# A change to a kernel

A Trainium2 kernel in raw Bass. Each change is traced through the code before it is run; then its result is given, and at the end why.

## The inputs

The reference program's inputs, by name, type and shape:

~~~text
L0_attn_resid: float32 [2, 1024, 128]
L0_attn_norm_w: float32 [128]
L0_attn_skip_w: float32 [256, 128]
L0_attn_in_w: float32 [256, 128]
L0_attn_conv_w: float32 [256, 1, 4]
L0_attn_conv_b: float32 [256]
L0_attn_Wd1: float32 [64, 256]
L0_attn_Wd2_w: float32 [256, 64]
L0_attn_Wd2_b: float32 [256]
L0_attn_WB: float32 [16, 256]
L0_attn_WC: float32 [16, 256]
L0_attn_A_log: float32 [256, 16]
L0_attn_W_D: float32 [256]
L0_attn_out_w: float32 [128, 256]
L0_ffn_Wqkv: float32 [6, 128, 3072]
L0_ffn_q_scale: float32 [6, 64]
L0_ffn_k_scale: float32 [6, 64]
L0_ffn_Wo: float32 [6, 1024, 128]
L0_ffn_ln_g: float32 [6, 128]
L0_ffn_ln_b: float32 [6, 128]
L0_ffn_W1: float32 [6, 128, 682]
L0_ffn_b1: float32 [6, 682]
L0_ffn_W2: float32 [6, 341, 128]
L0_ffn_b2: float32 [6, 128]
L0_c: float32 [2, 128]
L0_wmod: float32 [128, 768]
~~~

## The kernel

This version passes the check below. Parts that the changes do not touch are left out, as marked.

~~~python
from contextlib import ExitStack
import numpy as np
import concourse.bass as bass
from concourse import mybir
F32 = mybir.dt.float32
BF16 = mybir.dt.bfloat16
ALU = mybir.AluOpType
ACT = mybir.ActivationFunctionType
AX = mybir.AxisListType
P = 128
B, L, D = 2, 1024, 128
T = B * L
TILES = T // P
CH = 512
NCH = T // CH
E, N, DDELTA, DCONV = 256, 16, 64, 4
HALVES = E // P
EPS = 1e-5
DEPTH, HEADS, DH, WIN = 6, 16, 64, 32
INNER = HEADS * DH
PAIRS = HEADS // 2
STEP = 256
PHASE = PAIRS * L // STEP
NSTEPS = PHASE * B * 6
EXP_LN, GELU, SILU = 6, 10, 18
U_WO, U_MEAN, U_DEV, U_VAR, U_INV, U_Z, U_FFN, U_TAB = (6, 8), (7, 9), (8, 10), (10, 12), (11, 13), (12, 14), 16, 20
DI = int(D * 4 * 2 / 3)
MT = [(0, 128), (128, 128), (256, DI - 256)]
PAD = WIN
FAR = 1e30
LN_SCALE = 2.0 ** 16
NVEC = 9
def wait(eng, sem, value):
    if isinstance(value, int) and value <= 0:
        return
    eng.wait_ge(sem, value)
def load_set(nc, act, k):
    act.add_instruction(mybir.InstLoadActFuncSet(name=nc.get_next_instruction_name(), act_func_set_id=k))
def bcast_last(ap, n):
    return ap.unsqueeze(len(ap.shape)).to_broadcast(list(ap.shape) + [n])
def mamba_block(nc, d, keep):
    with ExitStack() as ctx:
        def sb(name, shape, dt=F32):
            return ctx.enter_context(nc.sbuf_tensor(name, shape, dt))
        def sem(name):
            return ctx.enter_context(nc.semaphore(name))
        XT, XRES, XS, MOD, ident, ones, epsc = (keep[k] for k in ("XT", "XRES", "XS", "MOD", "ident", "ones", "epsc"))
        W, QKS, QK4, TC, TS, MASKB, identb = (keep[k] for k in ("W", "QKS", "QK4", "TC", "TS", "MASKB", "identb"))
        ps = keep["ps"]
        H1 = sb("H1", [P, T])
        XN = sb("XN", [P, B, DCONV - 1 + L])
        scr = sb("scr", [P, 10, L])
        XC = sb("XC", [P, HALVES, T])
        DL = sb("DL", [P, HALVES, T])
        U = sb("U", [P, HALVES, T])
        SK = sb("SK", [P, HALVES, T])
        MID = sb("MID", [DDELTA + 2 * N, T])
        w_in = sb("w_in", [P, E])
        w_skip = sb("w_skip", [P, E])
        w_tap = sb("w_tap", [P, DCONV, E])
        w_cat = sb("w_cat", [P, HALVES, DDELTA + 2 * N])
        w_d2 = sb("w_d2", [DDELTA, E])
# ... lines 63 to 70 left out
        BQ = [scr[:, 0, :], scr[:, 1, :], scr[:, 2, :], scr[:, 3, :]]
        DU = [scr[:, 4, :], scr[:, 5, :]]
        HS = [scr[:, 6, :], scr[:, 7, :]]
        HC = [scr[:, 8, :], scr[:, 9, :]]
        AEP = ps[:, 0:2, :].rearrange("p a b -> p (a b)")
        B_rows = nc.dram_tensor("B_rows", (N, T), F32).ap()
        x_in = SK[:].rearrange("p h t -> p (h t)")[:, 0:T].rearrange("p (n m) -> p n m", m=D)
        CEN = U[:, 0, :].rearrange("p (c m) -> p c m", m=CH)
        DEV = U[:, 1, :].rearrange("p (c m) -> p c m", m=CH)
        RST = DL[:, 0, :].rearrange("p (c m) -> p c m", m=CH)
        RMS = DL[:, 1, :].rearrange("p (c m) -> p c m", m=CH)
        SOFT = scr[:, 6:10, :].rearrange("p a (k m) -> p (a k) m", m=CH)
        MASK = scr[:, 4, 0:4 * P]
# ... lines 84 to 104 left out
        xs_ready = sem("xs_ready")
        ld_qks, ld_tab, ld_w0, ld_mask, q4, tabs, s_half = (
            sem("t0_" + k) for k in ("ld_qks", "ld_tab", "ld_w", "ld_mask", "q4", "tabs", "s_half"))
        def chunk(t, c):
            return t[:, c * CH:(c + 1) * CH]
        def modcol(j, b):
            return MOD[:, j, b:b + 1]
        def xn_cols(c, tap=DCONV - 1):
            lo = (c % 2) * CH + tap
            return XN[:, c // 2, lo:lo + CH]
        block = ctx.enter_context(nc.Block())
        @block.sync
        def _(sp):
# ... lines 118 to 129 left out
            def fetch(b, n, k):
                src = B_rows[bass.ds(n, 1), b * L:(b + 1) * L].to_broadcast([P, L])
                sp.dma_start(BQ[k], src).then_inc(b_in[k], 16)
            def spill(b):
                sp.wait_ge(mid, 2 * b + 2)
                half = slice(b * L, (b + 1) * L)
                sp.dma_start(B_rows[:, half], MID[DDELTA:DDELTA + N, half]).then_inc(b_out[b], 16)
# ... lines 137 to 141 left out
            sp.wait_ge(b_out[1], 16)
            sp.dma_start(TC[0][:], d["tcos"]).then_inc(ld_tab, 16)
            sp.dma_start(TS[0][:], d["tsin"]).then_inc(ld_tab, 16)
            for t in range(3):
                sp.dma_start(W[:, :, t, :], d["Wqkv"][0, :, t * INNER:(t + 1) * INNER]
# ... lines 147 to 167 left out
        def _(pe):
            def turn(c):
                pe.wait_ge(ld_x[c], 16)
                wait(pe, s_xt, c - 1)
                for k in range(CH // P):
                    mm = nc.tensor.transpose(ps[:, c % 2, k * P:(k + 1) * P], x_in[:, c * 4 + k, :], ident[:])
                mm.then_inc(s_xtp, 1)
            def mean(c):
                pe.wait_ge(s_xt, c + 1)
                wait(pe, cen, c - 1)
                nc.tensor.matmul(ps[:, 2 + c % 2, :], ones[:], chunk(XT, c), start=True, stop=True).then_inc(mean_ps, 1)
            def var(c):
                pe.wait_ge(sq, c + 1)
                wait(pe, lnv, c)
                nc.tensor.matmul(ps[:, 4, :], ones[:], DEV[:, c, :], start=True, stop=True).then_inc(var_ps, 1)
            def square(c):
                pe.wait_ge(r_sq, c + 1)
                wait(pe, r_ln, c)
                nc.tensor.matmul(ps[:, 5, :], ones[:], DEV[:, c, :], start=True, stop=True).then_inc(r_ps, 1)
            def conv(c, h, bank):
                pe.wait_ge(xn, c + 1)
                for tap in range(DCONV):
                    mm = nc.tensor.matmul(ps[:, bank, :], w_tap[:, tap, h * P:(h + 1) * P], xn_cols(c, tap),
                                          start=(tap == 0), stop=(tap == DCONV - 1))
                mm.then_inc(conv_ps, 1)
            def skips(c, h, bank):
                nc.tensor.matmul(ps[:, bank, :], w_skip[:, h * P:(h + 1) * P], xn_cols(c),
                                 start=True, stop=True).then_inc(skip_ps, 1)
            def cat(c, bank):
                pe.wait_ge(xc, 2 * c + 2)
                for h in range(HALVES):
                    mm = nc.tensor.matmul(ps[0:DDELTA + 2 * N, bank, :], w_cat[:, h, :], chunk(XC[:, h, :], c),
                                          start=(h == 0), stop=(h == HALVES - 1))
                mm.then_inc(cat_ps, 1)
            def rate(c, h, bank):
                pe.wait_ge(mid, c + 1)
                nc.tensor.matmul(ps[:, bank, :], w_d2[:, h * P:(h + 1) * P], MID[0:DDELTA, c * CH:(c + 1) * CH],
                                 start=True, stop=True).then_inc(dl_ps, 1)
# ... lines 206 to 269 left out
            def spread(b, n):
                wait(pe, hc, (b * N + n) * HALVES)
                row = ident[DDELTA:DDELTA + 2 * N, DDELTA + N + n:DDELTA + N + n + 1].to_broadcast([2 * N, P])
                for k in range(2):
                    mm = nc.tensor.matmul(ps[:, 2 + k, :], row,
                                          MID[DDELTA:DDELTA + 2 * N, b * L + k * CH:b * L + (k + 1) * CH],
                                          start=True, stop=True)
                mm.then_inc(c_ps, 1)
            def state(b, n, h, first=False, last=False):
                pe.wait_ge(hc, (b * N + n) * HALVES + h + 1)
                if first:
                    wait(pe, y_d, b * HALVES)
                for k in range(2):
                    mm = nc.tensor.matmul(ps[:, 4 + 2 * h + k, :], ident[:], HC[h][:, k * CH:(k + 1) * CH],
                                          start=first, stop=last, skip_group_check=True)
                mm.then_inc(yacc, 1)
# ... lines 286 to 301 left out
            def out(c):
                pe.wait_ge(y_g, max(4, 2 * c + 2))
                for h in range(HALVES):
                    mm = nc.tensor.matmul(ps[:, c, :], w_out[:, h, :], chunk(XC[:, h, :], c),
                                          start=(h == 0), stop=(h == HALVES - 1))
                mm.then_inc(o_ps, 1)
            def mean2(c):
                pe.wait_ge(x_new, c + 1)
                pe.wait_ge(y_d, B * HALVES)
                nc.tensor.matmul(ps[:, 4 + c, :], ones[:], chunk(XRES, c), start=True, stop=True).then_inc(m2_ps, 1)
            def var2(c):
                pe.wait_ge(sq2, c + 1)
                nc.tensor.matmul(ps[:, c, :], ones[:], DEV[:, c, :], start=True, stop=True).then_inc(v2_ps, 1)
# ... lines 315 to 329 left out
            def turned(c):
                act.wait_ge(s_xtp, c + 1)
                nc.scalar.copy(chunk(XT, c), ps[:, c % 2, :]).then_inc(s_xt, 1)
            def deviation(c):
                act.wait_ge(cen, c + 1)
                nc.scalar.activation(DEV[:, c, :], CEN[:, c, :], ACT.Square).then_inc(sq, 1)
            def inverse(c):
                act.wait_ge(var_ps, c + 1)
                nc.scalar.activation(RST[:, c, :], ps[:, 4, :], ACT.Ln, bias=epsc[:]).then_inc(lnv, 1)
                act.wait_ge(lnv, c + 1)
                nc.scalar.activation(RST[:, c, :], RST[:, c, :], ACT.Exp, scale=-0.5).then_inc(rstd, 1)
            def power(c):
                act.wait_ge(hh, c + 1)
                nc.scalar.activation(DEV[:, c, :], chunk(H1, c), ACT.Square).then_inc(r_sq, 1)
            def level(c):
                act.wait_ge(r_ps, c + 1)
                nc.scalar.activation(RMS[:, c, :], ps[:, 5, :], ACT.Ln, bias=epsc[:]).then_inc(r_ln, 1)
                act.wait_ge(r_ln, c + 1)
                nc.scalar.activation(RMS[:, c, :], RMS[:, c, :], ACT.Exp, scale=-0.5).then_inc(r_rstd, 1)
            def silu(c, h, bank):
                act.wait_ge(conv_ps, 2 * c + h + 1)
                nc.scalar.activation(chunk(XC[:, h, :], c), ps[:, bank, :], ACT.Silu,
                                     bias=cols[:, h, 0:1]).then_inc(xc, 1)
            def gate_in(c, h, bank):
                act.wait_ge(skip_ps, 2 * c + h + 1)
                nc.scalar.activation(chunk(SK[:, h, :], c), ps[:, bank, :], ACT.Silu).then_inc(skip, 1)
            def middle(c, bank):
                act.wait_ge(cat_ps, c + 1)
                nc.scalar.copy(chunk(MID, c), ps[0:DDELTA + 2 * N, bank, :]).then_inc(mid, 1)
            def soft(c, banks):
                for h in range(HALVES):
                    n = 2 * c + h
                    act.wait_ge(dl_ps, n + 1)
                    nc.scalar.activation(SOFT[:, n, :], ps[:, banks[h], :], ACT.Abs,
                                         bias=cols[:, h, 1:2]).then_inc(sp_abs, 1)
                act.wait_ge(sp_abs, 2 * c + 2)
                both = SOFT[:, 2 * c:2 * c + 2, :]
                nc.scalar.activation(both, both, ACT.Exp, scale=-1.0).then_inc(sp_exp, 1)
                act.wait_ge(sp_exp, c + 1)
                nc.scalar.activation(both, both, ACT.Ln, bias=1.0).then_inc(sp_ln, 1)
# ... lines 370 to 417 left out
            def decay(b, n, h):
                t = (b * N + n) * HALVES + h
                wait(act, scan, t)
                nc.scalar.activation(AEP, DL[:, h, b * L:(b + 1) * L], ACT.Exp,
                                     scale=a_neg[:, h, bass.ds(n, 1)]).then_inc(ae, 1)
# ... lines 423 to 430 left out
            def deviation2(c):
                act.wait_ge(cen2, c + 1)
                nc.scalar.activation(DEV[:, c, :], CEN[:, c, :], ACT.Square).then_inc(sq2, 1)
            def inverse2(c):
                act.wait_ge(v2_ps, c + 1)
                nc.scalar.activation(RST[:, c, :], ps[:, c, :], ACT.Ln, bias=epsc[:]).then_inc(lnv2, 1)
                act.wait_ge(lnv2, c + 1)
                nc.scalar.activation(RST[:, c, :], RST[:, c, :], ACT.Exp, scale=-0.5).then_inc(rstd2, 1)
            def upper(c):
                act.wait_ge(z2, c + 1)
                nc.scalar.activation(XS[0:D // 2, c // 2, PAD + (c % 2) * CH:PAD + (c % 2 + 1) * CH],
                                     CEN[0:D // 2, c, :], ACT.Identity, bias=MOD[0:D // 2, 3, c // 2:c // 2 + 1],
                                     scale=MOD[0:D // 2, 4, c // 2:c // 2 + 1]).then_inc(xs_ready, 1)
# ... lines 444 to 456 left out
        def _(dve):
            def centre(c):
                dve.wait_ge(mean_ps, c + 1)
                nc.vector.tensor_tensor(CEN[:, c, :], chunk(XT, c), ps[:, 2 + c % 2, :], ALU.subtract).then_inc(cen, 1)
            def scaled(c):
                dve.wait_ge(rstd, c + 1)
                dve.wait_ge(sq, c + 1)
                nc.vector.tensor_tensor(CEN[:, c, :], CEN[:, c, :], RST[:, c, :], ALU.mult).then_inc(z, 1)
            def normed(c):
                dve.wait_ge(r_rstd, c + 1)
                dve.wait_ge(hh, c + 1)
                nc.vector.tensor_tensor(xn_cols(c), chunk(H1, c), RMS[:, c, :], ALU.mult).then_inc(xn, 1)
            centre(0)
            dve.wait_ge(s_mod, 1)
# ... lines 471 to 482 left out
            for i, j in enumerate((2, 5)):
                nc.vector.tensor_scalar(gtmp[:, i, 0, :], MOD[:, j, :], 0.0, 2.0, ALU.is_ge, ALU.mult).then_inc(s_modf, 1)
                nc.vector.scalar_tensor_tensor(gtmp[:, i, 1, :], MOD[:, j, :], -1.0, MOD[:, j, :],
                                               ALU.mult, ALU.max).then_inc(s_modf, 1)
            dve.wait_ge(s_modf, 6)
            nc.vector.tensor_scalar(gtmp[:, :, 1, :], gtmp[:, :, 1, :], 0.25, None, ALU.max).then_inc(s_modf, 1)
            dve.wait_ge(s_modf, 7)
            for i, j in enumerate((2, 5)):
                nc.vector.scalar_tensor_tensor(MOD[:, j, :], gtmp[:, i, 0, :], -1.0, gtmp[:, i, 1, :],
                                               ALU.add, ALU.mult).then_inc(s_modf, 1)
            dve.wait_ge(s_aexp, 1)
            nc.vector.tensor_scalar(a_neg[:], a_neg[:], -1.0, None, ALU.mult).then_inc(s_aneg, 1)
            def relu(c, banks):
                for h in range(HALVES):
                    n = 2 * c + h
                    dve.wait_ge(sp_abs, n + 1)
                    nc.vector.tensor_scalar(chunk(DL[:, h, :], c), ps[:, banks[h], :], cols[:, h, 1:2], 0.0,
                                            ALU.add, ALU.max).then_inc(relu_d, 1)
            def total(c):
                dve.wait_ge(sp_ln, c + 1)
                dve.wait_ge(relu_d, 2 * c + 2)
                both = DL[:, :, c * CH:(c + 1) * CH]
                nc.vector.tensor_tensor(both, both, SOFT[:, 2 * c:2 * c + 2, :], ALU.add).then_inc(delta, 1)
# ... lines 506 to 516 left out
            def do_scan(b, n, h):
                t = (b * N + n) * HALVES + h
                dve.wait_ge(ae, t + 1)
                dve.wait_ge(du, t + 1)
                wait(dve, hc, t - 1)
                nc.vector.tensor_tensor_scan(HS[h], AEP, DU[h], 0.0, ALU.mult, ALU.add).then_inc(scan, 1)
            def do_hc(b, n, h):
                t = (b * N + n) * HALVES + h
                dve.wait_ge(scan, t + 1)
                dve.wait_ge(c_ps, b * N + n + 1)
                wait(dve, yacc, t - 1)
                nc.vector.tensor_tensor(HC[h], HS[h], ps[:, 2:4, :].rearrange("p a b -> p (a b)"),
                                        ALU.mult).then_inc(hc, 1)
            for b in range(B):
                def one(n, b=b):
                    do_scan(b, n, 1)
                    do_hc(b, n, 0)
                    do_scan(b, n + 1, 0)
                    do_hc(b, n, 1)
# ... lines 536 to 542 left out
                for h in range(HALVES):
                    dve.wait_ge(yacc, (b + 1) * N * HALVES - 1 + h)
                    v = XC[:, h, b * L:(b + 1) * L]
                    nc.vector.scalar_tensor_tensor(v, v, cols[:, h, 2:3],
                                                   ps[:, 4 + 2 * h:6 + 2 * h, :].rearrange("p a b -> p (a b)"),
                                                   ALU.mult, ALU.add).then_inc(y_d, 1)
            def residual(c):
                dve.wait_ge(o_ps, c + 1)
                nc.vector.tensor_tensor(chunk(H1, c), chunk(H1, c), ps[:, c, :], ALU.add).then_inc(o_h, 1)
                dve.wait_ge(o_h, c + 1)
                nc.vector.scalar_tensor_tensor(chunk(XRES, c), chunk(H1, c), modcol(2, c // 2), chunk(XT, c),
                                               ALU.mult, ALU.add).then_inc(x_new, 1)
            def centre2(c):
                dve.wait_ge(m2_ps, c + 1)
                dve.wait_ge(x_new, c + 1)
                if c == 0:
                    dve.wait_ge(du, B * N * HALVES)
                nc.vector.tensor_tensor(CEN[:, c, :], chunk(XRES, c), ps[:, 4 + c, :], ALU.subtract).then_inc(cen2, 1)
            def scaled2(c):
                dve.wait_ge(rstd2, c + 1)
                dve.wait_ge(sq2, c + 1)
                nc.vector.tensor_tensor(CEN[:, c, :], CEN[:, c, :], RST[:, c, :], ALU.mult).then_inc(z2, 1)
            dve.wait_ge(s_modf, 9)
            residual(0)
# ... lines 567 to 578 left out
        def _(pool):
# ... lines 580 to 587 left out
            pool.wait_ge(ld_in, 64)
            nc.gpsimd.tensor_scalar(w_in[:], w_in[:], norm_w[:, 0:1], None, ALU.mult).then_inc(s_fold, 1)
            nc.gpsimd.tensor_scalar(w_skip[:], w_skip[:], norm_w[:, 0:1], None, ALU.mult).then_inc(s_taps, 1)
            pool.wait_ge(s_fold, 1)
            pool.wait_ge(s_pads, 2)
            nc.gpsimd.tensor_tensor(w_tap[:], w_tap[:], w_in[:].unsqueeze(1).to_broadcast([P, DCONV, E]),
                                    ALU.mult).then_inc(s_taps, 1)
            pool.wait_ge(s_modf, 2)
            for c in range(NCH):
                pool.wait_ge(z, c + 1)
                nc.gpsimd.tensor_scalar(chunk(H1, c), CEN[:, c, :], modcol(1, c // 2), modcol(0, c // 2),
                                        ALU.mult, ALU.add).then_inc(hh, 1)
            pool.wait_ge(ld_mask, 16)
            pool.wait_ge(s_id, 1)
# ... lines 602 to 604 left out
            for h in range(2):
                nc.gpsimd.tensor_copy(QK4[:, :, h, :], QKS[:, 0, :, :]).then_inc(q4, 1)
            def drives(c, h):
                if h == 0:
                    pool.wait_ge(delta, c + 1)
                    pool.wait_ge(r_ps, NCH)
                u = U[:, h, c * CH:(c + 1) * CH]
                nc.gpsimd.tensor_tensor(u, DL[:, h, c * CH:(c + 1) * CH], XC[:, h, c * CH:(c + 1) * CH],
                                        ALU.mult).then_inc(u_done, 1)
            def scale_table(k):
                if k == 0:
                    pool.wait_ge(q4, 2)
                    pool.wait_ge(ld_tab, 32)
                piece = (TC, TS)[k % 2][0][:, k // 2, :]
                nc.gpsimd.tensor_tensor(piece, piece, QK4[:].rearrange("p x h d -> p (x h d)"), ALU.mult).then_inc(tabs, 1)
            def drive(b, m, k, h):
                n = 4 * m + k
                t = (b * N + n) * HALVES + h
                pool.wait_ge(b_in[k], 16 * (b * (N // 4) + m + 1))
                wait(pool, scan, t - 1)
                nc.gpsimd.tensor_tensor(DU[h], U[:, h, b * L:(b + 1) * L], BQ[k], ALU.mult).then_inc(du, 1)
            def gate(c, h):
                if h == 0:
                    pool.wait_ge(y_d, (c // 2 + 1) * HALVES)
                v = chunk(XC[:, h, :], c)
                nc.gpsimd.tensor_tensor(v, v, chunk(SK[:, h, :], c), ALU.mult).then_inc(y_g, 1)
            for c in range(2):
                for h in range(HALVES):
# ... lines 633 to 659 left out
            for c in range(NCH):
                pool.wait_ge(z2, c + 1)
                lo = PAD + 1 + (c % 2) * CH
                nc.gpsimd.tensor_scalar(XS[D // 2:D, c // 2, lo:lo + CH], CEN[D // 2:D, c, :],
                                        MOD[D // 2:D, 4, c // 2:c // 2 + 1], MOD[D // 2:D, 3, c // 2:c // 2 + 1],
                                        ALU.mult, ALU.add).then_inc(xs_ready, 1)
def transformer_block(nc, d, keep):
    with ExitStack() as ctx:
        def sb(name, shape, dt=F32):
            return ctx.enter_context(nc.sbuf_tensor(name, shape, dt))
        def sem(name):
            return ctx.enter_context(nc.semaphore(name))
        XT, XRES, XS, MOD, ident, ones, epsc = (keep[k] for k in ("XT", "XRES", "XS", "MOD", "ident", "ones", "epsc"))
        W, QKS, QK4, MASKB, identb = (keep[k] for k in ("W", "QKS", "QK4", "MASKB", "identb"))
        ps = keep["ps"]
        WO = sb("WO", [P, PAIRS, D])
        W1 = sb("W1", [P, 2 * DI])
        W2 = sb("W2", [P, 3, D])
        VEC = sb("VEC", [P, NVEC, DEPTH])
        TC = keep["TC"] + [sb("TC1", [P, L // P, 2 * P])]
        TS = keep["TS"] + [sb("TS1", [P, L // P, 2 * P])]
        lnb = sb("lnb", [P, 1])
        QKT = sb("QKT", [P, 2, PAD + L])
        V = sb("V", [P, 16, 4, DH + 1])
        OT = sb("OT", [P, 2, PAIRS, CH])
        CEN = sb("CEN", [P, 2, CH])
        DEV = sb("DEV", [P, 2, CH])
        HID = sb("HID", [P, 2, 3, CH])
        SQ = sb("SQ", [P, 2, 8, DH])
        PC = sb("PC", [P, 2, 8, DH])
        PS = sb("PS", [P, 2, 8, DH])
        QK = sb("QK", [P, 2, 8, DH])
        SS = sb("SS", [P, 2, 16])
        RN = sb("RN", [P, 2, 16])
        MN = sb("MN", [P, 2, 4])
        PR = sb("PR", [P, 2, 2, P])
        PT = sb("PT", [P, 2, 2, P])
        RC = sb("RC", [P, 2, 4])
        ON = sb("ON", [P, 2, 4, DH])
        OUT = OT[:].rearrange("p c k m -> p (c k m)")[:, 0:T].rearrange("p (n m) -> p n m", m=D)
# ... lines 700 to 708 left out
        (q4, tabs, wo_ps, x1, mean_ps, cen, fsq, var_ps, lnv, rstd, z, xg, gate_ps, gel, up_ps, hid, w2_ps, x2) = (
            sem("f_" + k) for k in (
                "q4", "tabs", "wo_ps", "x1", "mean_ps", "cen", "sq", "var_ps", "lnv", "rstd", "z", "xg", "gate_ps",
                "gel", "up_ps", "hid", "w2_ps", "x2"))
# ... lines 713 to 718 left out
        def place(m):
            return m // PHASE % B, m // (2 * PHASE), m % PHASE // 4, m % 4, m % 2
        def x_cols(b, c):
            return XS[:, b, PAD + c * CH:PAD + (c + 1) * CH]
        def x_halves(b, c):
            lo = PAD + c * CH
            return (slice(0, D // 2), XS[0:D // 2, b, lo:lo + CH]), (slice(D // 2, D), XS[D // 2:D, b, lo + 1:lo + 1 + CH])
        def vec(k, l, size=P):
            return VEC[0:size, k, l:l + 1]
        block = ctx.enter_context(nc.Block())
        @block.sync
        def _(sp):
            def load_pair(l, i):
                sp.dma_start(W[:, i, :, :], qkv_dram[l, :, i]).then_inc(w_pair[i], 16)
            def load_tables(l):
                sp.dma_start(TC[l % 2][:], d["tcos"]).then_inc(w_tab[l % 2], 16)
                sp.dma_start(TS[l % 2][:], d["tsin"]).then_inc(w_tab[l % 2], 16)
            def load_w1(l):
                sp.dma_start(W1[:], d["W1"][l]).then_inc(w_1, 16)
            def load_w2(l):
                sp.dma_start(W2[:, 0:2, :], d["W2"][l, 0:256, :].rearrange("(k p) m -> p k m", p=P)).then_inc(w_2, 16)
                sp.dma_start(W2[0:DI - 256, 2, :], d["W2"][l, 256:DI, :]).then_inc(w_2, 16)
# ... lines 741 to 752 left out
            for n in range(NSTEPS + PHASE):
                u, t = n % PHASE, n // PHASE - 1
                if n < NSTEPS:
# ... lines 756 to 762 left out
                    sp.dma_start(V[0:WIN, k1:k0 + 2, 2:4, :], V[P - WIN:P, k1 - 1:k0 + 1, 0:2, :]).then_inc(v_sh[n % 4], 16)
                    if b == 1 and s == 3 and l + 1 < DEPTH:
                        sp.wait_ge(v_ps, n + 1)
                        wait(sp, w_pair[i], 16 * l)
                        load_pair(l + 1, i)
                    if u == 2 and b == 0 and 1 <= l < DEPTH - 1:
                        sp.wait_ge(prods, n - 2)
                        wait(sp, w_tab[(l + 1) % 2], 32 * ((l + 2) // 2 - 1))
                        load_tables(l + 1)
                if t >= 1 and t % 2 == 1 and t < 2 * DEPTH - 1:
                    l = t // 2 + 1
                    if u == U_WO[1] + 1:
                        sp.wait_ge(wo_ps, 2 * t + 2)
                        sp.wait_ge(w_o, 16 * l)
                        sp.dma_start(WO[:], wo_dram[l]).then_inc(w_o, 16)
                    if u == U_FFN + 1:
                        sp.wait_ge(up_ps, 6 * t + 6)
                        sp.wait_ge(w_1, 16 * l)
# ... lines 781 to 789 left out
            for i in range(PAIRS):
                sp.wait_ge(w_pair[i], 16 * (DEPTH - 1))
            for i in range(2):
                sp.wait_ge(w_tab[i], 32 * (DEPTH // 2 - 1 + i))
            for k in range(4):
                sp.wait_ge(v_sh[k], 8 * NSTEPS)
            sp.wait_ge(ld_vec, 16 * 7)
            sp.wait_ge(w_o, 16 * DEPTH)
            sp.wait_ge(w_1, 16 * DEPTH)
            sp.wait_ge(w_2, 32 * DEPTH)
        def window(slot, quad):
            return quad // 2 * 4 + slot * 2 + quad % 2
        spread_tiles = [(0, 0), (1, 2), (0, 1), (1, 3), (0, 2), (1, 0), (0, 3), (1, 1)]
        @block.tensor
        def _(pe):
            def out_transposed(n):
                m = n - 8
                if not 0 <= m < NSTEPS:
                    return
                wait(pe, pr, min(n - 5, NSTEPS))
                wait(pe, oT, m)
                pe.wait_ge(on, m + 1)
                for k in range(2):
                    src = ON[:, m % 2, :, :].rearrange("p (k h) d -> p k (h d)", k=2)[:, k, :]
                    mm = nc.tensor.transpose(ps[:, 3, (1 + k) * P:(2 + k) * P], src, ident[:])
                mm.then_inc(oT_ps, 1)
# ... lines 816 to 851 left out
            def qk_transposed(n):
                m = n - 4
                if not 0 <= m < NSTEPS:
                    return
                wait(pe, qkT, m)
                pe.wait_ge(qk, m + 1)
                for x in range(2):
                    for k in range(2):
                        src = QK[:, m % 2, :, :].rearrange("p (k x h) d -> p k x (h d)", k=2, x=2)[:, k, x, :]
                        mm = nc.tensor.transpose(ps[:, 2, (x * 2 + k) * P:(x * 2 + k + 1) * P], src, ident[:])
                mm.then_inc(qkT_ps, 1)
            def project(n):
                if n >= NSTEPS:
                    return
                b, l, i, s, par = place(n)
                if s == 0 and b == 0:
                    wait(pe, w_pair[i], 16 * l)
                if s % 2 == 0 and i == 0 and l > 0:
                    pe.wait_ge(x2, 2 * (n // PHASE - 2) + s // 2 + 1)
                wait(pe, prods, n - 1)
# ... lines 872 to 881 left out
            def p_transposed(n):
                m = n - 6
                if not 0 <= m < NSTEPS:
                    return
                wait(pe, pT, m)
                wait(pe, on, m)
                pe.wait_ge(pr, m + 1)
                for h in range(2):
                    mm = nc.tensor.transpose(ps[:, 6, (2 + h) * P:(3 + h) * P], PR[:, m % 2, h, :], ident[:])
                mm.then_inc(pT_ps, 1)
            def out_proj(t, c):
                l, k0 = t // 2, 2 * t + c
                if t % 2 == 0 and c == 0:
                    pe.wait_ge(w_o, 16 * (l + 1))
                pe.wait_ge(oT, PHASE * (t + 1) - 2 + 2 * c)
                if c == 0:
                    wait(pe, x2, 2 * t)
                if c == 1:
                    pe.wait_ge(cen, k0)
                for k in range(PAIRS):
                    mm = nc.tensor.matmul(ps[:, 7, :], WO[:, k, :], OT[:, c, k, :], start=(k == 0), stop=(k == PAIRS - 1))
                mm.then_inc(wo_ps, 1)
            def mean(t, c):
                k0 = 2 * t + c
                pe.wait_ge(x1, k0 + 1)
                nc.tensor.matmul(ps[:, 7, :], ones[:], x_cols(t % 2, c), start=True, stop=True).then_inc(mean_ps, 1)
            def var(t, c):
                k0 = 2 * t + c
                pe.wait_ge(fsq, k0 + 1)
                if c == 0:
                    pe.wait_ge(cen, k0 + 2)
                if c == 1:
                    pe.wait_ge(lnv, k0)
                nc.tensor.matmul(ps[:, 7, :], ones[:], DEV[:, c, :], start=True, stop=True).then_inc(var_ps, 1)
            def feed_forward(t, n):
# ... lines 917 to 930 left out
                for k in range(6):
                    c, m = k // 3, k % 3
                    m0, size = MT[m]
                    if k < 2:
                        pe.wait_ge(gel, 6 * t + 5 + k)
                    else:
                        pe.wait_ge(hid, 6 * t + k - 1)
                    nc.tensor.matmul(ps[0:size, banks[k % 2], :], W1[:, m0:m0 + size], CEN[:, c, :],
# ... lines 939 to 947 left out
            for n in range(NSTEPS + PHASE):
                u, t = n % PHASE, n // PHASE - 1
                if u == U_FFN + 1 and t >= 0:
                    pe.wait_ge(x2, 2 * t + 1)
                qk_transposed(n)
# ... lines 953 to 957 left out
                if t >= 0:
                    for c in range(2):
                        if u == U_WO[c]:
                            out_proj(t, c)
                        if u == U_MEAN[c]:
                            mean(t, c)
                        if u == U_VAR[c]:
                            var(t, c)
                    if u == U_FFN:
                        feed_forward(t, n)
            for c in range(NCH):
# ... lines 969 to 974 left out
        def _(act):
            load_set(nc, act, EXP_LN)
            act.wait_ge(s_lnb, 1)
            def norm_pair(n):
                p = (n - 3) // 2
                if n % 2 == 0 or not 0 <= p < NSTEPS // 2:
                    return
                act.wait_ge(ssm, p + 1)
                nc.scalar.activation(SS[:, p % 2, :], SS[:, p % 2, :], ACT.Ln, scale=LN_SCALE).then_inc(lns, 1)
                act.wait_ge(lns, p + 1)
                wait(act, qk, 2 * p - 2)
                nc.scalar.activation(RN[:, p % 2, :], SS[:, p % 2, :], ACT.Exp, scale=-0.5, bias=lnb[:]).then_inc(rn, 1)
            def exponents(n):
                m = n - 5
                if not 0 <= m < NSTEPS:
                    return
                act.wait_ge(mn, m + 1)
                wait(act, pT_ps, m - 1)
                for h in range(2):
                    for slot in range(2):
                        e = nc.scalar.activation(PR[:, m % 2, h, slot * DH:(slot + 1) * DH],
                                                 ps[:, 3 + h, slot * DH:(slot + 1) * DH], ACT.Exp, scale=-1.0,
                                                 bias=MN[:, m % 2, 2 * h + slot:2 * h + slot + 1])
                e.then_inc(pr, 1)
            def copy_out(n):
                m = n - 8
                if not 0 <= m < NSTEPS:
                    return
                b, l, i, s, par = place(m)
                act.wait_ge(oT_ps, m + 1)
                act.wait_ge(s_ps, min(n - 4, NSTEPS))
                act.wait_ge(mn, min(n - 4, NSTEPS))
                if i == 0 and m >= PHASE:
                    act.wait_ge(wo_ps, 2 * (m // PHASE - 1) + s // 2 + 1)
                nc.scalar.copy(OT[:, s // 2, i, (s % 2) * STEP:(s % 2 + 1) * STEP].rearrange("p (w k c) -> p k w c", w=2, k=2),
                               ps[:, 3, P:3 * P].rearrange("p (k w c) -> p k w c", k=2, w=2)).then_inc(oT, 1)
            def copy_qk(n):
                m = n - 4
                if not 0 <= m < NSTEPS:
                    return
                b, l, i, s, par = place(m)
                act.wait_ge(qkT_ps, m + 1)
                wait(act, s_ps, m - 2)
                c0 = PAD + s * STEP
                nc.scalar.copy(QKT[:, :, c0:c0 + STEP], ps[:, 2, :].rearrange("p (x c) -> p x c", x=2)).then_inc(qkT, 1)
            def squares(n):
                if n >= NSTEPS:
                    return
                act.wait_ge(qk_ps, n + 1)
                wait(act, ss, n - 1)
                nc.scalar.activation(SQ[:, n % 2, :, :].rearrange("p a d -> p (a d)"), ps[:, n % 2, :],
                                     ACT.Square).then_inc(sq, 1)
            def copy_p(n):
                m = n - 6
                if not 0 <= m < NSTEPS:
                    return
                act.wait_ge(pT_ps, m + 1)
                wait(act, o_ps, m - 1)
                nc.scalar.copy(PT[:, m % 2, :, :].rearrange("p h q -> p (h q)"), ps[:, 6, 2 * P:4 * P]).then_inc(pT, 1)
            def copy_v(n):
                if n >= NSTEPS:
                    return
                act.wait_ge(v_ps, n + 1)
                if n < 6:
                    act.wait_ge(s_ones, 2)
                wait(act, o_ps, n - 7)
                k0 = 2 * (n % 8)
                nc.scalar.copy(V[:, k0:k0 + 2, 0:2, 0:DH],
                               ps[:, 5, 2 * P:4 * P].rearrange("p (k a d) -> p k a d", k=2, d=DH)).then_inc(v_cp, 1)
            def deviation(t, c):
                act.wait_ge(cen, 2 * t + c + 1)
                nc.scalar.activation(DEV[:, c, :], CEN[:, c, :], ACT.Square).then_inc(fsq, 1)
            def inverse(t, c):
                k0 = 2 * t + c
                act.wait_ge(var_ps, k0 + 1)
                nc.scalar.activation(DEV[:, c, :], ps[:, 7, :], ACT.Ln, bias=epsc[:]).then_inc(lnv, 1)
                act.wait_ge(lnv, k0 + 1)
                nc.scalar.activation(DEV[:, c, :], DEV[:, c, :], ACT.Exp, scale=-0.5).then_inc(rstd, 1)
            def gates(t, n):
                banks = (2, 7)
                if t == 0:
                    act.wait_ge(ld_vec, 16 * 7)
                for k in range(6):
                    c, m = k // 3, k % 3
                    m0, size = MT[m]
                    act.wait_ge(gate_ps, 6 * t + k + 1)
                    wait(act, w2_ps, 2 * t)
                    nc.scalar.activation(HID[0:size, c, m, :], ps[0:size, banks[k % 2], :], ACT.Gelu,
                                         bias=vec(6 + m, t // 2, size)).then_inc(gel, 1)
            for n in range(NSTEPS + PHASE):
                u, t = n % PHASE, n // PHASE - 1
                norm_pair(n)
                copy_qk(n)
                exponents(n)
                if u == U_FFN and t >= 0:
                    load_set(nc, act, GELU)
                copy_out(n)
                squares(n)
                copy_p(n)
                copy_v(n)
                if u == U_FFN and t >= 0:
                    gates(t, n)
                    load_set(nc, act, EXP_LN)
                if t >= 0:
                    for c in range(2):
                        if u == U_DEV[c]:
                            deviation(t, c)
                        if u == U_INV[c]:
                            inverse(t, c)
            for c in range(NCH):
                act.wait_ge(fT_ps, c + 1)
                nc.scalar.copy(OUT[:, 4 * c:4 * c + 4, :].rearrange("p k m -> p (k m)"), ps[:, 2 + c, :]).then_inc(fcp, 1)
        @block.vector
        def _(dve):
            def least(n):
                m = n - 5
                if not 0 <= m < NSTEPS:
                    return
                dve.wait_ge(s_ps, m + 1)
                wait(dve, pr, m - 1)
                nc.vector.tensor_reduce(MN[:, m % 2, :].rearrange("p (h a) -> p h a", h=2),
                                        ps[:, 3:5, 0:P].rearrange("p h (a d) -> p h a d", d=DH),
                                        AX.X, ALU.min).then_inc(mn, 1)
            def normalise(n):
                m = n - 7
                if not 0 <= m < NSTEPS:
                    return
                dve.wait_ge(o_ps, m + 1)
                o = ps[:, 5:7, 0:2 * (DH + 1)].rearrange("p s (h d) -> p s h d", h=2)
                inv = RC[:, m % 2, :].rearrange("p (s h) -> p s h", s=2)
                wait(dve, on, m - 1)
                nc.vector.reciprocal(inv.unsqueeze(3), o[:, :, :, DH:DH + 1]).then_inc(rc, 1)
                dve.wait_ge(rc, m + 1)
                wait(dve, oT_ps, m - 1)
                nc.vector.tensor_tensor(ON[:, m % 2, :, :].rearrange("p (s h) d -> p s h d", s=2), o[:, :, :, 0:DH],
                                        bcast_last(inv, DH), ALU.mult).then_inc(on, 1)
            def norms(n):
                if n >= NSTEPS:
                    return
                p, k = n // 2, n % 2
                dve.wait_ge(sq, n + 1)
                wait(dve, rn, p - 1)
                nc.vector.tensor_reduce(SS[:, p % 2, 8 * k:8 * k + 8], SQ[:, n % 2, :, :], AX.X, ALU.add).then_inc(ss, 1)
            def clamp_pair(n):
                p = n // 2 - 1
                if n % 2 or not 0 <= p < NSTEPS // 2:
                    return
                dve.wait_ge(ss, 2 * p + 2)
                nc.vector.tensor_scalar(SS[:, p % 2, :], SS[:, p % 2, :], 1e-24, None, ALU.max).then_inc(ssm, 1)
            def tables(n):
# ... lines 1125 to 1127 left out
                b, l, i, s, par = place(m)
                if i == 0 and b == 0:
                    wait(dve, tabs, 8 * (l - 1) + 2 * s + 2)
                dve.wait_ge(sq, m + 1)
                wait(dve, rot, m - 1)
                src = ps[:, par, :].rearrange("p (k c) -> p k c", k=2)
                nc.vector.tensor_tensor(PC[:, par, :, :].rearrange("p (k a) d -> p k (a d)", k=2), src,
                                        TC[l % 2][:, 2 * s:2 * s + 2, :], ALU.mult)
                nc.vector.tensor_tensor(PS[:, par, :, :].rearrange("p (k a) d -> p k (a d)", k=2), src,
                                        TS[l % 2][:, 2 * s:2 * s + 2, :], ALU.mult).then_inc(prods, 1)
            def add_attn(t, c):
                dve.wait_ge(wo_ps, 2 * t + c + 1)
                for half, x in x_halves(t % 2, c):
                    add = nc.vector.tensor_tensor(x, x, ps[half, 7, :], ALU.add)
                add.then_inc(x1, 1)
            def centre(t, c):
                dve.wait_ge(mean_ps, 2 * t + c + 1)
                dve.wait_ge(x1, 2 * t + c + 1)
                wait(dve, up_ps, 6 * t)
                nc.vector.tensor_tensor(CEN[:, c, :], x_cols(t % 2, c), ps[:, 7, :], ALU.subtract).then_inc(cen, 1)
            def hidden(t, n):
                banks = (2, 7)
                for k in range(6):
                    c, m = k // 3, k % 3
                    m0, size = MT[m]
                    dve.wait_ge(up_ps, 6 * t + k + 1)
                    dve.wait_ge(gel, 6 * t + k + 1)
                    nc.vector.scalar_tensor_tensor(HID[0:size, c, m, :], ps[0:size, banks[k % 2], :], vec(3 + m, t // 2, size),
                                                   HID[0:size, c, m, :], ALU.add, ALU.mult).then_inc(hid, 1)
            def add_ffn(t, n):
                banks = (2, 7)
                if t == 0:
                    dve.wait_ge(ld_vec, 16 * 7)
                for c in range(2):
                    dve.wait_ge(w2_ps, 2 * t + c + 1)
                    for half, x in x_halves(t % 2, c):
                        add = nc.vector.scalar_tensor_tensor(x, ps[half, banks[c], :], VEC[half, 2, t // 2:t // 2 + 1], x,
                                                             ALU.add, ALU.add)
                    add.then_inc(x2, 1)
            for n in range(NSTEPS + PHASE):
                u, t = n % PHASE, n // PHASE - 1
                least(n)
                normalise(n)
                clamp_pair(n)
                tables(n)
                norms(n)
                if t >= 0:
                    for c in range(2):
                        if u == U_WO[c]:
                            add_attn(t, c)
                        if u == U_MEAN[c]:
                            centre(t, c)
                    if u == U_FFN:
                        hidden(t, n)
                        add_ffn(t, n)
            for c in range(NCH):
                dve.wait_ge(x2, 4 * DEPTH)
                for half, x in x_halves(c // 2, c % 2):
                    o = slice(c * CH, (c + 1) * CH)
                    last = nc.vector.scalar_tensor_tensor(XT[half, o], x, MOD[half, 5, c // 2:c // 2 + 1],
                                                          XRES[half, o], ALU.mult, ALU.add)
                last.then_inc(fin, 1)
        @block.gpsimd
        def _(pool):
            nc.gpsimd.memset(VEC[:], 0.0).then_inc(s_vz, 1)
            nc.gpsimd.memset(V[:, :, :, DH:DH + 1], 1.0).then_inc(s_ones, 1)
            nc.gpsimd.memset(QKT[:, :, 0:PAD], 0.0).then_inc(s_ones, 1)
            pool.wait_ge(s_ones, 2)
            nc.gpsimd.memset(V[0:WIN, 0:16:8, 2:4, :], 0.0).then_inc(s_v0, 1)
            nc.gpsimd.memset(lnb[:], float(np.log(LN_SCALE) / 2)).then_inc(s_lnb, 1)
            def scale_rows(l):
                wait(pool, tabs, 8 * (l - 1))
                for h in range(2):
                    nc.gpsimd.tensor_copy(QK4[:, :, h, :], QKS[:, l, :, :]).then_inc(q4, 1)
            def scale_tables(l, j):
                pool.wait_ge(q4, 2 * l)
                pool.wait_ge(w_tab[l % 2], 32 * ((l + 1) // 2))
                for tab in (TC, TS):
                    piece = tab[l % 2][:, 2 * j:2 * j + 2, :]
                    nc.gpsimd.tensor_tensor(piece, piece, QK4[:].rearrange("p x h d -> p (x h d)").unsqueeze(1)
                                            .to_broadcast([P, 2, 2 * P]), ALU.mult).then_inc(tabs, 1)
            def rotate(n):
                m = n - 2
                if not 0 <= m < NSTEPS:
                    return
                pool.wait_ge(prods, m + 1)
                wait(pool, qkT_ps, m - 1)
                par, hd = m % 2, DH // 2
                nc.gpsimd.tensor_tensor(QK[:, par, :, 0:hd], PC[:, par, :, 0:hd], PS[:, par, :, hd:DH], ALU.add)
                nc.gpsimd.tensor_tensor(QK[:, par, :, hd:DH], PC[:, par, :, hd:DH], PS[:, par, :, 0:hd],
                                        ALU.add).then_inc(rot, 1)
                pool.wait_ge(rot, m + 1)
                pool.wait_ge(rn, m // 2 + 1)
                nc.gpsimd.tensor_tensor(QK[:, par, :, :], QK[:, par, :, :], bcast_last(RN[:, m // 2 % 2, 8 * par:8 * par + 8], DH),
                                        ALU.mult).then_inc(qk, 1)
            def scaled(t, c):
                k0 = 2 * t + c
                if t == 0 and c == 0:
                    pool.wait_ge(ld_vec, 16 * 7)
                pool.wait_ge(rstd, k0 + 1)
                pool.wait_ge(cen, k0 + 1)
                pool.wait_ge(fsq, k0 + 1)
                nc.gpsimd.tensor_tensor(CEN[:, c, :], CEN[:, c, :], DEV[:, c, :], ALU.mult).then_inc(z, 1)
            def affine(t, c):
                k0 = 2 * t + c
                pool.wait_ge(z, k0 + 1)
                nc.gpsimd.tensor_scalar(CEN[:, c, :], CEN[:, c, :], vec(0, t // 2), vec(1, t // 2),
                                        ALU.mult, ALU.add).then_inc(xg, 1)
            for n in range(NSTEPS + PHASE):
                u, t = n % PHASE, n // PHASE - 1
                b, l, i, s, par = place(n)
                rotate(n)
                if b == 1 and l + 1 < DEPTH and U_TAB <= u < U_TAB + 4:
                    if u == U_TAB:
                        scale_rows(l + 1)
                    scale_tables(l + 1, u - U_TAB)
                if t >= 0:
                    for c in range(2):
                        if u == U_Z[c]:
                            scaled(t, c)
                        if u == U_Z[c] + 1:
                            affine(t, c)
def adaln_kernel(nc, d):
    with ExitStack() as ctx:
        def sb(name, shape, dt=F32):
            return ctx.enter_context(nc.sbuf_tensor(name, shape, dt))
        keep = {
            "XT": sb("XT", [P, T]),
            "XRES": sb("XRES", [P, T]),
            "XS": sb("XS", [P, B, PAD + L + 1]),
            "MOD": sb("MOD", [P, 6, B]),
            "ident": sb("ident", [P, P]),
            "ones": sb("ones", [P, P]),
            "epsc": sb("epsc", [P, 1]),
            "W": sb("W", [P, PAIRS, 3, P]),
            "QKS": sb("QKS", [P, DEPTH, 2, DH]),
            "QK4": sb("QK4", [P, 2, 2, DH]),
            "TC": [sb("TC0", [P, L // P, 2 * P])],
            "TS": [sb("TS0", [P, L // P, 2 * P])],
            "MASKB": sb("MASKB", [P, 2, 2, P], BF16),
            "identb": sb("identb", [P, P], BF16),
            "ps": ctx.enter_context(nc.psum_tensor("ps", [P, 8, CH], F32)),
        }
        mamba_block(nc, d, keep)
        transformer_block(nc, d, keep)
def rotary_tables():
    half = np.arange(0, DH, 2, dtype=np.float32)
    inv_freq = (np.float32(1.0) / np.float32(10000.0) ** (half / np.float32(DH))).astype(np.float32)
    t = np.arange(L, dtype=np.float32)
    freqs = t[:, None] * inv_freq[None, :]
    base = ((half + np.float32(0.4 * DH)) / np.float32(1.4 * DH)).astype(np.float32)
    power = (t - L // 2) / (WIN // 2)
# ... lines 1280 to 1283 left out
    out = []
    for tab in (c2, s2):
        qk = np.stack([tab * sc2 * np.float32(-np.sqrt(DH)), tab * (np.float32(1.0) / sc2)], 1)
        qk = np.repeat(qk[:, :, None, :], 2, axis=2).reshape(L // P, P, 4 * DH)
        out.append(np.ascontiguousarray(qk.transpose(1, 0, 2)).astype(np.float32))
    return out
def score_mask():
    q = np.arange(P)[:, None] % WIN
    c = np.arange(2 * WIN)[None, :]
    ok = (c >= q) & (c <= q + WIN)
    m = np.where(ok, 0.0, FAR).astype(np.float32)
    m = np.broadcast_to(m[:, None, None, None, :], (P, 2, 2, 2, 2 * WIN)).copy()
    m[0:WIN, 1, :, 0, 0:WIN] = FAR
    return m.reshape(P, -1)
def kernel(**inputs):
# ... lines 1299 to 1303 left out
    def give(name, a):
        a = np.ascontiguousarray(a)
        arrays["in_" + name] = a
        return nc.dram_tensor("in_" + name, a.shape, _mybir.dt.from_np(a.dtype), kind="ExternalInput").ap()
# ... lines 1308 to 1311 left out
    def halves(v):
        return v.reshape(HALVES, P, -1).transpose(1, 0, 2)
    d = {
# ... lines 1315 to 1331 left out
        "b1T": give("b1T", f["b1"].T),
        "qks": give("qks", np.broadcast_to(np.stack([f["q_scale"], f["k_scale"]], 1)[None], (P, DEPTH, 2, DH))),
        "tcos": give("tcos", tcos),
        "tsin": give("tsin", tsin),
        "mask": give("mask", score_mask()),
    }
    d["out"] = nc.dram_tensor("out", (TILES, P, D), F32, kind="ExternalOutput").ap().rearrange("n p m -> p n m")
# ... lines 1339 to 1342 left out
~~~

## The check

Each version is built for the chip and then run in the instruction-level simulator with its race detector on. The run must end, and the outputs must be finite and agree with the reference within bounds. A version can fail by a data race, a semaphore race, a deadlock, NaN or inf, wrong values, a read of memory that it has not written, or a refusal by the build. The simulator fills memory that was never written with NaN and refuses most reads of bytes that still belong to an earlier tile.

## Change 1, to the kernel above

~~~diff
--- before.py
+++ after.py
@@ -23,7 +23,7 @@
 PHASE = PAIRS * L // STEP
 NSTEPS = PHASE * B * 6
 EXP_LN, GELU, SILU = 6, 10, 18
-U_WO, U_MEAN, U_DEV, U_VAR, U_INV, U_Z, U_FFN, U_TAB = (6, 8), (7, 9), (8, 10), (10, 12), (11, 13), (12, 14), 16, 20
+U_WO, U_MEAN, U_DEV, U_VAR, U_INV, U_Z, U_FFN, U_TAB = (6, 8), (7, 9), (8, 10), (10, 12), (11, 13), (12, 14), 16, 17
 DI = int(D * 4 * 2 / 3)
 MT = [(0, 128), (128, 128), (256, DI - 256)]
 PAD = WIN
@@ -1050,11 +1050,11 @@
                 nc.scalar.activation(DEV[:, c, :], ps[:, 7, :], ACT.Ln, bias=epsc[:]).then_inc(lnv, 1)
                 act.wait_ge(lnv, k0 + 1)
                 nc.scalar.activation(DEV[:, c, :], DEV[:, c, :], ACT.Exp, scale=-0.5).then_inc(rstd, 1)
-            def gates(t, n):
+            def gates(t, n, ks):
                 banks = (2, 7)
                 if t == 0:
                     act.wait_ge(ld_vec, 16 * 7)
-                for k in range(6):
+                for k in ks:
                     c, m = k // 3, k % 3
                     m0, size = MT[m]
                     act.wait_ge(gate_ps, 6 * t + k + 1)
@@ -1068,13 +1068,19 @@
                 exponents(n)
                 if u == U_FFN and t >= 0:
                     load_set(nc, act, GELU)
-                copy_out(n)
-                squares(n)
-                copy_p(n)
-                copy_v(n)
-                if u == U_FFN and t >= 0:
-                    gates(t, n)
+                    copy_p(n)
+                    copy_v(n)
+                    gates(t, n, (0,))
+                    copy_out(n)
+                    gates(t, n, (1,))
+                    squares(n)
+                    gates(t, n, (2, 3, 4, 5))
                     load_set(nc, act, EXP_LN)
+                else:
+                    copy_out(n)
+                    squares(n)
+                    copy_p(n)
+                    copy_v(n)
                 if t >= 0:
                     for c in range(2):
                         if u == U_DEV[c]:
@@ -1199,13 +1205,13 @@
                 wait(pool, tabs, 8 * (l - 1))
                 for h in range(2):
                     nc.gpsimd.tensor_copy(QK4[:, :, h, :], QKS[:, l, :, :]).then_inc(q4, 1)
-            def scale_tables(l, j):
+            def scale_table(l, j):
                 pool.wait_ge(q4, 2 * l)
                 pool.wait_ge(w_tab[l % 2], 32 * ((l + 1) // 2))
-                for tab in (TC, TS):
-                    piece = tab[l % 2][:, 2 * j:2 * j + 2, :]
-                    nc.gpsimd.tensor_tensor(piece, piece, QK4[:].rearrange("p x h d -> p (x h d)").unsqueeze(1)
-                                            .to_broadcast([P, 2, 2 * P]), ALU.mult).then_inc(tabs, 1)
+                tab = (TC, TS)[j % 2]
+                piece = tab[l % 2][:, 2 * (j // 2):2 * (j // 2) + 2, :]
+                nc.gpsimd.tensor_tensor(piece, piece, QK4[:].rearrange("p x h d -> p (x h d)").unsqueeze(1)
+                                        .to_broadcast([P, 2, 2 * P]), ALU.mult).then_inc(tabs, 1)
             def rotate(n):
                 m = n - 2
                 if not 0 <= m < NSTEPS:
@@ -1237,10 +1243,13 @@
                 u, t = n % PHASE, n // PHASE - 1
                 b, l, i, s, par = place(n)
                 rotate(n)
-                if b == 1 and l + 1 < DEPTH and U_TAB <= u < U_TAB + 4:
+                if b == 1 and l + 1 < DEPTH and u >= U_TAB:
                     if u == U_TAB:
                         scale_rows(l + 1)
-                    scale_tables(l + 1, u - U_TAB)
+                    elif (u - U_TAB) % 2 == 0:
+                        scale_table(l + 1, (u - U_TAB) // 2 - 1)
+                if b == 0 and l > 0 and u == 1:
+                    scale_table(l, 7)
                 if t >= 0:
                     for c in range(2):
                         if u == U_Z[c]:
~~~

### Trace

1. The diff, hunk by hunk.
- Hunk 1: `U_TAB` goes from 20 to 17.
- Hunk 2: `gates` takes a list `ks`. It touches `HID`, banks 2 and 7, `gate_ps`, `gel`.
- Hunk 3: at `u == U_FFN`, ScalarE runs `copy_p`, `copy_v`, gate 0, `copy_out`, gate 1, `squares`, gates 2 to 5. It touches banks 0 to 3 and 5 to 7, and `pT`, `v_cp`, `oT`, `sq`, `gel`.
- Hunk 4: `scale_table(l, j)` scales one piece of `TC` or `TS` and increments `tabs` once.
- Hunk 5: the eight pieces are spread over steps, and piece 7 moves to `b == 0`, `u == 1` of its own layer.

2. Schedule of the pieces. `PHASE` = 8·1024/256 = 32. With `b == 1`, `scale_rows` runs at u = 17. `scale_table` runs at u = 19, 21, …, 31 with j = 0, 1, …, 6. Piece 7 runs at n = 64l + 1. Does the tail phase add a stray piece? For n = 384 to 415, `place` gives b = 0 and l = 6, so at n = 385 the test `b == 0 and l > 0 and u == 1` holds and `scale_table(6, 7)` is issued. No `l < DEPTH` guard stands on that line. Step 6 follows it.

3. Counts and pieces for l = 1 to 5. Piece j is table j % 2, rows 2(j//2) and 2(j//2) + 1. That is the old order: TC rows 0 to 1, TS rows 0 to 1, TC rows 2 to 3, and so on to TS rows 6 to 7. Each layer gives 8 increments. `tables` waits `8 * (l - 1) + 2 * s + 2`: for l = 1 that is 2, 4, 6, 8, and for l = 5 it is 34 to 40. Each value still means that both tables hold rows up to 2s + 1.

4. Can the late piece 7 form a cycle? The wait for 8l belongs to m = 64l + 3. GpSimd issues piece 7 after `rotate(64l + 1)`, which has m = 64l − 1 and needs `prods >= 64l`, `qkT_ps >= 64l − 2` and `rn >= 32l`. `norm_pair` gives that `rn` at n = 64l + 1 with p = 32l − 1, from `ssm >= 32l`, which `clamp_pair(64l)` produces. The offset of m in `tables` is left out. `rotate(n)` consumes `prods` for m = n − 2, and `tables` waits `rot >= m − 1`. `tables` for m = 64l + 3 comes after all of these VectorE producers in program order, so piece 7 does not wait on its own consumer.

5. Is `QK4` intact for piece 7? `scale_rows(l + 1)` runs at n = 64l + 49, behind `wait(pool, tabs, 8 * (l - 1))` with the argument l + 1, that is `tabs >= 8l`, which includes piece 7. The reload of the same table slot waits `prods >= n − 2` at n = 64(l + 1) + 2, after all VectorE reads of layer l, and those reads waited for `tabs >= 8l`. Both are ordered.

6. The stray call `scale_table(6, 7)` at n = 385. Its first line is `pool.wait_ge(q4, 2 * l)`, that is `q4 >= 12`. In this block `q4` is the semaphore `f_q4`, and the printed increments are in `scale_rows`, two per call. `scale_rows(l + 1)` runs under `l + 1 < DEPTH`, so for arguments 1 to 5. The total is 10. The two increments in `mamba_block` go to `t0_q4`, a separate semaphore. The passing waits agree with a start at 0: `scale_tables(1, ·)` waited for 2 after the first `scale_rows`. The GpSimd stream of the block is printed whole, and no sixth call exists. The value 12 is never reached.

7. The second wait of that call confirms it. `w_tab[0] >= 32 * (7 // 2)` = 96. Loads into slot 0 are layers 2 and 4, and the final wait of the sync engine is `32 * (DEPTH // 2 - 1 + 0)` = 64. That wait cannot be met either.

8. What stalls behind GpSimd at n = 385. `rotate(385)`, m = 383, is issued before the stall, so attention drains. The tail phase has t = 11: `scaled(11, 0)` at u = 12 and `affine` at u = 13 are never issued, so `z` and `xg` stop at 22. GpSimd itself never ends, which is enough for a hang. The Trainium skill, Debugging Trainium Hangs, names unsatisfiable semaphore waits as the usual cause.

9. Does the ScalarE reorder fail earlier, first at n = 48 (t = 0)? The deciding lines of `feed_forward`, `project`, `scores`, `values` and the TensorE step order are left out. The printed part shows the following.
- Gate 0 waits `gate_ps >= 1`, from `feed_forward`, which TensorE issues last in step 48. A cycle would need TensorE in step 48 to wait for `copy_out(48)` or `squares(48)`.
- `out_transposed(48)` has m = 40 and waits `oT >= 40`, given by `copy_out(47)`. `copy_out(48)` gives 41, wanted in step 49.
- `project(48)` waits `prods >= 47`, from m = 46, which needs `sq >= 47` from `squares(46)`.
- On VectorE, `norms(48)` waits `sq >= 49` from `squares(48)`, now behind gates 0 and 1, and `hidden` follows it. Gate 1 needs the second gate matmul, into bank 7. The printed loop waits on `gel >= 6t + 5 + k` and `hid`, and `gel >= 5` comes after `squares(48)` on ScalarE. No printed wait makes gate 0 or 1 depend on `hid`.
The printed lines show no cycle here.

10. Races from the reorder. Each moved function keeps its own waits. `squares(48)` still waits `qk_ps >= 49` and `ss >= 47`. `copy_out(48)` still waits `oT_ps`, `s_ps >= 44` and `mn >= 44` before it reads bank 3, and `out_transposed(49)` waits `oT >= 41` before it writes there. `copy_p` and `copy_v` now run earlier relative to `copy_out`: `copy_p` waits `pT_ps` and `o_ps >= m − 1`, and `copy_v` waits `v_ps` and `o_ps >= n − 7`. An implied order is lost: `pT` and `v_cp` no longer cover `copy_out(48)`. Their printed consumer `p_transposed` writes bank 6, not bank 3; `scores`, which writes bank 3, is left out. `gel` still counts k = 0 to 5 in order. `Square` and the copies ran under the GELU set before the change too, between the same two `load_set` calls.

11. Weighing. The wait `q4 >= 12` at n = 385 fails on every schedule, with a second unmeetable wait behind it. A race or an earlier cycle from the ScalarE reorder would be met first, at n = 48, but the printed lines show none. An earlier cycle would also be a deadlock. The forecast is a hang of GpSimd in the tail phase.

Verdict before the run: it deadlocks (chance of passing: 2 in 100).

### Result

The version deadlocked.

~~~text
DeadlockException: Deadlock detected!
simulate(): machine quiescent with 13 timeline(s) still parked — deadlock:
  The program has branches, so an instruction said to be still to come may never run.
  Core 0: PL is stuck at I-48524 (EventSemaphore, just before kernel.py:1213): f_q4 (Sem220) is 10 and must be >= 12. Everything found on this core that adds to it has run; PL I-47914 (TensorCopy, kernel.py:1207) is the last in program order.
  Core 0: DVE is stuck at I-45527 (EventSemaphore, just before kernel.py:1161): f_up_ps (Sem234) is 66 and must be >= 67. PE I-28685 (Matmult, kernel.py:938) would add 1, but comes 10 instructions after I-28669, where PE is stuck; 5 more instructions would add to it.
  Core 0: PE is stuck at I-28669 (Matmult, kernel.py:929): f_xg (Sem231) is 22 and must be >= 23. PL I-48531 (TensorScalarPtr, kernel.py:1240) would add 1, but comes 4 instructions after I-48524, where PL is stuck; 1 more instruction would add to it.
  Core 0: SP is stuck at I-3212 (DMACopy, kernel.py:787): fcp (Sem240) is 0 and must be >= 1. ACT I-38550 (TensorCopy, kernel.py:1092) would add 1, but comes 13 instructions after I-38531, where ACT is stuck; 3 more instructions would add to it.
  Core 0: ACT is stuck at I-38531 (EventSemaphore, just before kernel.py:1062): f_gate_ps (Sem232) is 66 and must be >= 67. PE I-28669 (Matmult, kernel.py:929) would add 1, but PE is stuck at it; 5 more instructions would add to it.
~~~

## Trying a fix

Step 6 of the trace already found it: the stray `scale_table(6, 7)` at n = 385 is where PL parks, with `f_q4` at 10 and 12 needed. DVE, PE, SP and ACT are parked behind it through `f_xg` at 22. The repair must keep piece 7 to layers that exist.

~~~diff
--- before.py
+++ after.py
@@ -1249,5 +1249,5 @@
                     elif (u - U_TAB) % 2 == 0:
                         scale_table(l + 1, (u - U_TAB) // 2 - 1)
-                if b == 0 and l > 0 and u == 1:
+                if b == 0 and 0 < l < DEPTH and u == 1:
                     scale_table(l, 7)
                 if t >= 0:
~~~

With `0 < l < DEPTH` the call at n = 385 is gone, while layers 1 to 5 keep piece 7 and `tabs` still reaches 40. GpSimd then goes on to `scaled(11, 0)` and the rest of the tail. The ScalarE reorder ran through t = 10 without a deadlock. What remains is a race or wrong values over the lost order of `copy_p` and `copy_out`, which left-out lines such as `scores` may decide; that weighs little. Chance of passing: 87 in 100.

The patched version passed the check.

The run confirms the repair, though the patched version was not run on a chip. The guard cures the fault: the call for layer 6 is gone and no needed order is lost or added. It gives up no part of the change. The ScalarE order and the spread of the table pieces stand as change 1 wrote them. No run tested either of these two parts alone, so the pass covers them only together. The printed code shows no other place to mend.

## Why change 1 failed

The rule is that a wait above the sum of all increments on its semaphore can never be met. It comes from the code alone: `range(NSTEPS + PHASE)` reaches steps in which `place` names a layer that does not exist. Before the change, `b == 1 and l + 1 < DEPTH` stood in front of both scaling calls and kept them out of the tail. A chip would hang too (not run).

The trace in hindsight. Step 6 decided it, and steps 2 and 7 hold as well. Step 8 is right about `xg` at 22 but false in "the usual cause": the skill page lists unsatisfiable waits as one of three usual causes. Step 1 is false in counting bank 1 for hunk 3: at `u == U_FFN` n is always even, so `squares` reads `ps[:, n % 2, :]` at bank 0 only. Step 10 is false in calling `p_transposed` a consumer of both `pT` and `v_cp`: it waits on `pT`, `on` and `pr`, and no wait on `v_cp` is printed.

The second unmeetable wait of step 7, 96 against 64, was not reached and is gone with the guarded call. Steps 4, 9 and 10 rested in part on left-out lines of `tables`, `feed_forward`, `project` and `scores`. The failing run already showed that the ScalarE order formed no cycle for t = 0 to 10. The pass of the patched version extends that to t = 11, and its race detector found no race in that order.

To carry over. When work is moved to a new condition inside a loop that runs a drain phase past `NSTEPS`, evaluate the condition on the drain indices, where the layer index reaches `DEPTH`. Compare the largest value of each wait there with the total of the increments on that semaphore.
